# A change to a kernel

A Trainium2 kernel in raw Bass. Each change is traced through the code before it is run; then its result is given, and at the end why.

## The kernel

This version passes the check below. Parts that the changes do not touch are left out, as marked.

~~~python
from contextlib import ExitStack
import numpy as np
import concourse.bass as bass
from concourse import mybir
F32 = mybir.dt.float32
U32 = mybir.dt.uint32
BF16 = mybir.dt.bfloat16
ALU = mybir.AluOpType
ACT = mybir.ActivationFunctionType
AX_X = mybir.AxisListType.X
P = 128
T = 256
NB = 16
H = 16
# ... lines 15 to 25 left out
    def sb(self, name, shape, dt=F32):
        return self.ctx.enter_context(self.nc.sbuf_tensor(f"{self.name}_{name}", shape, dt))
# ... lines 28 to 39 left out
        self.engine, self.sem, self.n = engine, sem, 0
# ... lines 41 to 49 left out
        "earlier": scope.sb("earlier", [P, P]), "eps": scope.sb("eps", [P, 1]),
# ... lines 51 to 68 left out
def load(nc, scope, pairs):
    with Scope(nc, scope.name + "_load") as s:
        landed = s.sems("landed")
        with nc.Block() as block:
            @block.sync
            def _(sp):
                for dst, src in pairs:
                    sp.dma_start(dst, src, allow_slow_non_contiguous=True).then_inc(landed, 16)
                sp.wait_ge(landed, 16 * len(pairs))
# ... lines 78 to 80 left out
def gate_and_norm(nc, c, x, xn, s=None, g=None, gate=False, norm=True, out=None, affine=None):
# ... lines 82 to 84 left out
    with Scope(nc, "norm") as q:
# ... lines 86 to 92 left out
        def cols(k):
            return slice(k * W, (k + 1) * W)
# ... lines 95 to 164 left out
def load_padded_columns(nc, scope, pairs):
    with Scope(nc, scope.name + "_pad") as s:
        zeroed, landed = s.sems("zeroed landed")
        with nc.Block() as block:
            @block.gpsimd
            def _(pool):
                for i, (dst, _) in enumerate(pairs):
                    nc.gpsimd.memset(dst, 0.0).then_inc(zeroed, 1)
            @block.sync
            def _(sp):
                sp.wait_ge(zeroed, len(pairs))
                for dst, src in pairs:
                    v = src.rearrange("(j g d) -> g d j", j=4, g=4)
                    for g in range(4):
                        sp.dma_start(dst[32 * g:32 * g + 8, :], v[g], allow_slow_non_contiguous=True).then_inc(landed, 16)
                sp.wait_ge(landed, 64 * len(pairs))
        s.barrier()
def pad_heads(nc, dst, src):
    return nc.vector.tensor_copy(dst.rearrange("p j (g e) -> p (j g) e", g=4)[:, :, 0:8],
                                 src.rearrange("p (h d) -> p h d", d=8))
def l0_attention(nc, c, d, x, x_home, xn, s_out, scratch):
    WIN, HD, NG = 64, 8, 4
# ... lines 187 to 190 left out
    NS = NSEQ * NPAIR
    TOK = H * WIN
    with Scope(nc, "a0") as s:
# ... lines 194 to 199 left out
        band_rows = nc.dram_tensor("a0_band_rows", (2, 2, T, TOK), F32).ap()
        v = s.sb("v", [P, 2, 2, H, 32])
        A, B = s.sb("A", [P, NG, 4, NK]), s.sb("B", [P, NG, 4, 320])
# ... lines 203 to 205 left out
        with Scope(nc, "a0t") as t:
# ... lines 207 to 213 left out
            step, zeroed, table, landed = t.sems("step zeroed table landed")
            mm = t.sems("mm")
            with nc.Block() as block:
# ... lines 217 to 233 left out
                def _(sp):
                    for n in names + ["Wo"]:
                        sp.dma_start(w[n][:], d[n]).then_inc(landed, 16)
                    sp.dma_start(rel[:], d["relpos_tableT"]).then_inc(landed, 16)
                    sp.wait_ge(zeroed, 1)
                    for g in range(4):
                        sp.dma_start(wo[32 * g:32 * g + HD, :, :],
                                     d["Wo"].rearrange("(j g d) f -> g d j f", j=4, g=4)[g]).then_inc(landed, 16)
                    sp.wait_ge(landed, 16 * 10)
                @block.tensor
                def _(pe):
                    pe.wait_ge(landed, 16 * 10)
# ... lines 246 to 259 left out
                def _(dve):
                    link = Link(dve, step)
                    dve.wait_ge(zeroed, 1)
                    dve.wait_ge(landed, 16 * 10)
# ... lines 264 to 275 left out
                    for n, (a, bias, sum_) in enumerate((("k", "brk", "shift_k"), ("q", "brq", "shift_q"))):
# ... lines 277 to 279 left out
                        for g in range(4):
                            r = slice(32 * g, 32 * g + 32)
# ... lines 282 to 284 left out
                            link(nc.vector.tensor_tensor(rb[a][r, :, g, :], e,
                                                         rt[a][r, :, 0:1].broadcast_to([32, 4, WIN]), ALU.subtract))
            t.barrier()
        qT, kT = s.sb("qT", [P, NG, T]), s.sb("kT", [P, NG, T])
# ... lines 289 to 291 left out
        NL, NPR, NPT, NST = 4, 6, 4, 8
# ... lines 293 to 300 left out
        (proj_mm, q_kept, k_kept, lo_kept, hi_kept, v_kept, log_kept, y_kept, shifted, row_out, zeroed, masked, logit_mm,
         logits,         probs, tr_mm, pt_kept, pv_mm, o_kept, inverted, o_ready, x_back, key_cut, *ins_) = s.sems(
            "proj_mm q_kept k_kept lo_kept hi_kept v_kept log_kept y_kept shifted row_out zeroed masked logit_mm logits probs "
            "tr_mm pt_kept pv_mm o_kept inverted o_ready x_back key_cut key_in0 key_in1 key_in2 key_in3 query_in0 query_in1 query_in2 query_in3")
        key_in, query_in = ins_[:NG], ins_[NG:]
        tile = (slice(0, P), slice(P, NK))
        turned = (slice(0, T), slice(T, NK))
# ... lines 308 to 324 left out
        def toks(b):
            return slice(b * T, (b + 1) * T)
        with nc.Block() as block:
            @block.tensor
            def _(pe):
                def project(n):
# ... lines 331 to 340 left out
                    elif what in ("lo", "hi"):
                        kind, t = 1 - i // 2, i % 2
                        src, tab = ((qT, rb["k"]), (kT, rb["q"]))[kind]
                        pe.wait_ge((q_kept, k_kept)[kind], 2 * (b + 1))
                        for half in range(2):
                            j = 2 * (what == "hi") + half
                            ins = nc.tensor.matmul(pj[:, 0, half * T:(half + 1) * T], src[:, j, t * P:(t + 1) * P],
# ... lines 348 to 363 left out
                def logit(p):
# ... lines 365 to 369 left out
                    for t in range(2):
                        for i in range(2):
                            g = 2 * (p % 2) + i
                            r = slice(32 * g, 32 * g + 32)
                            nc.tensor.matmul(lb[:, 2 * (p % 2) + i, tile[t]], qA[r, b % 2, j, t * P:(t + 1) * P],
                                             kA[r, b % 2, j, 0:P * (t + 1)], start=t == 0, stop=False,
                                             tile_position=(32 * g, 0), skip_group_check=True)
                    pe.wait_ge(key_cut, p // 2 + 1)
                    for i in range(2):
                        dst, bh = lb[:, 2 * (p % 2) + i, :], B[:, j, 2 * (p % 2) + i, :]
                        nc.tensor.matmul(dst[:, 0:P], bh[:, 0:P], c["ident"][:], start=False, stop=False, is_transpose=True,
                                         skip_group_check=True)
                        nc.tensor.matmul(dst[0:64, P:2 * P], bh[:, P:P + 64], c["ident"][:], start=False, stop=False,
                                         is_transpose=True, skip_group_check=True)
                        nc.tensor.matmul(dst[:, 2 * P:NK], bh[:, 192:320], c["ident"][:], start=False, stop=True,
                                         is_transpose=True, skip_group_check=True).then_inc(logit_mm, 1)
                def transpose(p, i):
# ... lines 387 to 390 left out
                    src = pr[:, h % NPR, :]
                    nc.tensor.transpose(tb[:, i, 0:P], src[:, 0:P], c["ident"][:])
                    nc.tensor.transpose(tb[:, i, P:2 * P], src[:, P:2 * P], c["ident"][:])
                    nc.tensor.transpose(tb[:, i, 2 * P:NK], src[:, 2 * P:NK], c["ident"][:]).then_inc(tr_mm, 1)
                def weigh(p):
# ... lines 396 to 400 left out
                    for kt in range(2):
                        for i in range(2):
                            g = 2 * (p % 2) + i
                            ins = nc.tensor.matmul(ob[32 * g:32 * g + 32, 0, kt * P:T], v[:, b % 2, kt, 2 * (p % NPAIR) + i, :],
                                                   pt[:, (2 * p + i) % NPT, turned[kt]], start=kt == 0, stop=kt == 1,
                                                   tile_position=(0, 32 * g), skip_group_check=True)
# ... lines 407 to 424 left out
            def _(act):
                def keep(n):
# ... lines 427 to 430 left out
                    if what == "q":
                        if b:
                            act.wait_ge(shifted, 8 * b)
                        for half in range(2):
                            j = 2 * i + half
                            ins = nc.scalar.activation(qT[:, j, :], pj[:, 0, half * T:(half + 1) * T], ACT.Identity,
# ... lines 437 to 485 left out
            def _(dve):
# ... lines 487 to 502 left out
                def add_band(p, i):
                    h, j = 2 * p + i, (p % NPAIR) // 2
                    dve.wait_ge(logit_mm, h + 1)
# ... lines 506 to 533 left out
            def _(sp):
                def windows(b, j):
                    rows = band_rows[b % 2]
                    def window(kind, block, first, n):
                        base = rows[kind]
# ... lines 539 to 541 left out
                    if b:
                        sp.wait_ge(logit_mm, 2 * (NPAIR * (b - 1) + 2 * j + 2))
                    for dst, src in ((B[0:64, j, :, 0:P], window(1, 0, 0, P)),
# ... lines 545 to 547 left out
                        sp.dma_start(dst, src).then_inc(key_in[j], 16)
# ... lines 549 to 551 left out
                    for dst, src in ((A[0:64, j, :, 0:64], window(0, 0, 63, 64)),
# ... lines 553 to 555 left out
                        sp.dma_start(dst, src).then_inc(query_in[j], 16)
# ... lines 557 to 569 left out
                sp.wait_ge(logit_mm, 2 * NS)
# ... lines 571 to 573 left out
            def _(pool):
# ... lines 575 to 588 left out
                def shift(b, i):
                    if b >= 2:
                        pool.wait_ge(logit_mm, 2 * NPAIR * (b - 1))
                    for dst, src, kept, n in ((qA, qT, q_kept, "shift_q"), (kA, kT, k_kept, "shift_k")):
                        pool.wait_ge(kept, 2 * b + i + 1)
                        for j in (2 * i, 2 * i + 1):
                            nc.gpsimd.tensor_scalar(dst[:, b % 2, j, :], src[:, j, :], cols[n][:, j:j + 1], None,
# ... lines 596 to 622 left out
def l0_ffn(nc, c, d, xn, g_out):
    F, ST = 512, 9
    NF = F // P
    with Scope(nc, "f0") as s:
# ... lines 627 to 629 left out
        one = s.sb("one", [1, 1])
# ... lines 631 to 653 left out
        with Scope(nc, "f0b") as t:
# ... lines 655 to 661 left out
            with nc.Block() as block:
                @block.sync
                def _(sp):
                    for i in range(ST):
# ... lines 666 to 668 left out
                        for k, (name, st) in enumerate((("up_weights", i), ("down_weights", ST - 1 - i))):
                            sp.dma_start(wt[:, i % 2, k, :], d[name][st].rearrange("k r c -> (k r c)").unsqueeze(0)
                                         .broadcast_to([P, 2 * F])).then_inc(w_in[i % 2], 16)
                def stage(eng, link, i, k, src, dst, tm, st, flip):
                    rows = src.shape[0]
                    n, nb = 2 ** st, F // (2 * 2 ** st)
                    y = src.rearrange("p (m r n) -> p m r n", r=2, n=n)
                    o = dst.rearrange("p (m r n) -> p m r n", r=2, n=n)
                    w = wt[0:rows, i % 2, k, :].rearrange("p (m n r c) -> p m n r c", m=nb, n=n, r=2, c=2)
# ... lines 678 to 822 left out
def l1_ffn(nc, c, d, xn, g_out):
    SL, DQ, K = 64, 32, 2
    with Scope(nc, "f1") as s:
# ... lines 826 to 840 left out
        load(nc, s, [(w1[:], d["w1"].rearrange("(a p) n -> p a n", p=P)), (w2[:], d["w2"]), (slot[:], d["slot_initT"]),
# ... lines 842 to 847 left out
                     (tau[:], d["tau"].unsqueeze(0).broadcast_to([P, 1]))]
# ... lines 849 to 852 left out
        with Scope(nc, "f1t") as t:
            ps = t.banks("ps", 2)
            meaned, mm, step = t.sems("meaned mm step")
            with nc.Block() as block:
# ... lines 857 to 864 left out
                def _(dve):
# ... lines 866 to 874 left out
                    link(nc.vector.tensor_tensor(gh[:], ps[:, 0, 0:3 * SL].rearrange("p (a n) -> p a n", a=3),
                                                 bhh[:].unsqueeze(2).broadcast_to([P, 3, SL]), ALU.add))
# ... lines 877 to 893 left out
        A, B, C, D = ([bk[k][:, i, :] for k in range(K)] for i in range(4))
# ... lines 895 to 1091 left out
def l2_attention(nc, c, d, xn, s_out):
# ... lines 1093 to 1098 left out
    NS = NSEQ * NP2
    with Scope(nc, "a2") as s:
# ... lines 1101 to 1103 left out
        rows = nc.dram_tensor("a2_bias_rows", (H, P, T + P), F32).ap()
        load(nc, s, [(wqkv[:].rearrange("p m e -> p (m e)"), d["qkv"].rearrange("p m n e -> p (m n e)")),
                     (wo[:], d["out_w"].rearrange("n e x -> (n e) x").rearrange("(c p) x -> p c x", p=P))])
        with Scope(nc, "a2t") as t:
# ... lines 1108 to 1112 left out
            with nc.Block() as block:
# ... lines 1114 to 1122 left out
                def _(sp):
                    sp.dma_start(rb[:], d["rpe_bias"]).then_inc(in_, 16)
                    sp.wait_ge(ready, 1)
                    sp.dma_start(rows, rev[:].unsqueeze(1).broadcast_to([H, P, T + P])).then_inc(out_, 16)
                    sp.wait_ge(out_, 16)
                    for tile in range(2):
                        src = bass.AP(tensor=rows.tensor, offset=rows.offset + T - 1 - P * tile,
                                      ap=[[T + P - 1, P], [P * (T + P), H], [1, P * (tile + 1)]])
                        sp.dma_start(bias[:, :, P * tile:P * (2 * tile + 1)], src).then_inc(spread, 16)
                    sp.wait_ge(spread, 32)
            t.barrier()
        qT, kT = s.sb("qT", [P, NP2, T]), s.sb("kT", [P, NP2, T])
        v = s.sb("v", [P, 2, 2, H * HD])
        NL, NPR, NPT, NST = 4, 6, 4, 8
# ... lines 1137 to 1143 left out
        (proj_mm, qk_kept, v_kept, y_kept, logit_mm, logits, probs, inv, scaled, tr_mm, pt_kept, pv_mm, o_kept) = s.sems(
            "proj_mm qk_kept v_kept y_kept logit_mm logits probs inv scaled tr_mm pt_kept pv_mm o_kept")
        tile = (slice(0, P), slice(P, NK))
        turned = (slice(0, T), slice(T, NK))
# ... lines 1148 to 1163 left out
        def toks(b):
            return slice(b * T, (b + 1) * T)
        with nc.Block() as block:
            @block.tensor
            def _(pe):
# ... lines 1169 to 1188 left out
                def logit(p):
# ... lines 1190 to 1193 left out
                    for t in range(2):
                        for i in range(2):
                            r = slice(HD * i, HD * i + HD)
                            ins = nc.tensor.matmul(lb[:, 2 * (p % 2) + i, tile[t]], qT[r, j, t * P:(t + 1) * P],
                                                   kT[r, j, 0:P * (t + 1)], start=True, stop=True)
                            if t:
                                ins.then_inc(logit_mm, 1)
                def transpose(p, i):
# ... lines 1202 to 1205 left out
                    src = pr[:, h % NPR, :]
                    nc.tensor.transpose(tb[:, i, 0:P], src[:, 0:P], c["ident"][:])
                    nc.tensor.transpose(tb[:, i, P:2 * P], src[:, P:2 * P], c["ident"][:])
                    nc.tensor.transpose(tb[:, i, 2 * P:NK], src[:, 2 * P:NK], c["ident"][:]).then_inc(tr_mm, 1)
                def weigh(p):
# ... lines 1211 to 1215 left out
                    for kt in range(2):
                        for i in range(2):
                            o, col = ob[HD * i:HD * i + HD, 0, kt * P:T], HD * (2 * j + i)
                            ins = nc.tensor.matmul(o, v[:, b % 2, kt, col:col + HD], pt[:, (2 * p + i) % NPT, turned[kt]],
                                                   start=kt == 0, stop=kt == 1, skip_group_check=True)
# ... lines 1221 to 1236 left out
            def _(act):
                def keep(n):
                    _, _, what, b, i = jobs[n]
                    act.wait_ge(proj_mm, n + 1)
                    if what == "qk":
                        dst = (qT, kT)[i % 2][:, 2 * (i // 2):2 * (i // 2) + 2, :].rearrange("p j t -> p (j t)")
                        nc.scalar.activation(dst, pj[:, 0, :], ACT.Copy).then_inc(qk_kept, 1)
# ... lines 1244 to 1267 left out
            def _(dve):
# ... lines 1269 to 1276 left out
                def add_bias(p, i):
                    h, head = 2 * p + i, 2 * (p % NP2) + i
                    dve.wait_ge(logit_mm, h + 1)
                    if h >= NL:
                        dve.wait_ge(probs, 2 * (h - NL) + 2)
                    for t in range(2):
                        q = 2 * i + t
                        nc.vector.tensor_tensor_reduce(out=lg[:, h % NL, tile[t]], in0=lb[:, h % NL, tile[t]],
                                                       in1=bias[:, head, tile[t]], scale=-SC, scalar=3e38, op0=ALU.add,
                                                       op1=ALU.min,
                                                       accum_out=nmax[:, p % NST, q:q + 1]).then_inc(logits, 1)
                def turn(p, i):
                    h = 2 * p + i
                    dve.wait_ge(tr_mm, h + 1)
                    if h >= NPT:
                        dve.wait_ge(pv_mm, (h - NPT) // 2 + 1)
                    nc.vector.tensor_copy(pt[:, h % NPT, :], tb[:, i, 0:NK]).then_inc(pt_kept, 1)
                for n in at(-1, 1):
                    keep(n)
                for p in range(NS + 4):
                    for i in range(2):
                        if p < NS:
                            add_bias(p, i)
                        if i == 0 and 1 <= p < NS + 1:
                            dve.wait_ge(probs, 4 * p)
                            nc.vector.reciprocal(rinv[:, (p - 1) % NST, :], rsum[:, (p - 1) % NST, :]).then_inc(inv, 1)
                        if 2 <= p < NS + 2:
                            turn(p - 2, i)
                    for n in at(p, 1):
                        keep(n)
            @block.gpsimd
            def _(pool):
                for p in range(NS):
                    pool.wait_ge(inv, p + 1)
                    for i in range(2):
                        h = 2 * p + i
                        for t in range(2):
                            q = 2 * i + t
                            ins = nc.gpsimd.tensor_scalar(pr[:, h % NPR, tile[t]], pr[:, h % NPR, tile[t]],
                                                          rinv[:, p % NST, q:q + 1], None, ALU.mult)
                        ins.then_inc(scaled, 1)
        s.barrier()
def make_iota(nc, s, n):
    whole = s.sb("iota_int", [P, n], mybir.dt.int32)
    real = s.sb("iota", [P, n])
    with Scope(nc, "iota") as t:
        made, kept = t.sems("made kept")
        with nc.Block() as block:
            @block.gpsimd
            def _(pool):
                nc.gpsimd.iota(whole[:], pattern=[[1, n]], base=0, channel_multiplier=0).then_inc(made, 1)
            @block.vector
            def _(dve):
                dve.wait_ge(made, 1)
                nc.vector.tensor_copy(real[:], whole[:]).then_inc(kept, 1)
        t.barrier()
    return real
def l2_ffn_tables(n):
    half = P // 2
    freq = (1.0 / np.float32(10000.0) ** (np.arange(0, P, 2, dtype=np.float32) / np.float32(P))).astype(np.float32)
    ang = freq.astype(np.float64)[:, None] * np.arange(n)[None, :]
    co, si = np.cos(ang), np.sin(ang)
    both = [np.concatenate(v, 0) for v in ((co, co), (si, -si), (si, co))]
    assert both[0].shape == (2 * half, n)
    return np.stack(both, 1).astype(np.float32)
def relative_attention(nc, c, d, src, xa, out):
    HD, NG = 8, 4
    NPAIR = H // 2
    NSEQ = xa.shape[1] // T
    NS = NSEQ * NPAIR
    with Scope(nc, "r2") as s:
# ... lines 1348 to 1354 stand in the diff
        load(nc, s, [(wv[:], d["wv"]), (trig[:], d["trig"])])
        with Scope(nc, "r2t") as t:
            wp_ = {"wq": (t.sb("wq", [P, P]), wq), "wk": (t.sb("wk", [P, P]), wk)}
            zeroed, landed, padded = t.sems("zeroed landed padded")
            with nc.Block() as block:
                @block.gpsimd
                def _(pool):
                    for n in (wq, wk, wo, wpos, v):
                        nc.gpsimd.memset(n[:], 0.0)
                    nc.gpsimd.memset(pick[:], 0.0).then_inc(zeroed, 1)
                    pool.wait_ge(zeroed, 1)
                    nc.gpsimd.memset(v[:, :, :, :, HD:HD + 1], 1.0)
                    nc.gpsimd.affine_select(out=pick[:].rearrange("p (g e) -> p g e", g=4),
                                            in_=pick[:].rearrange("p (g e) -> p g e", g=4), compare_op=ALU.not_equal,
                                            fill=1.0, base=-HD, pattern=[[-32, 4], [0, 32]], channel_multiplier=1)
# ... lines 1370 to 1376 stand in the diff
                def _(sp):
                    for n in wp_:
                        sp.dma_start(wp_[n][0][:], d[n]).then_inc(landed, 16)
                    sp.wait_ge(zeroed, 1)
# ... lines 1381 to 1394 stand in the diff
        m = s.sb("turned_q", [P, 2, 2, T])
        g_ = s.sb("position_q", [P, NG_, T])
        pr, pt = s.sb("probs", [P, NPR, 2, T]), s.sb("probs_T", [P, NPT, 2, T])
        nmax = s.sb("neg_max", [P, NST, 2])
        o_raw, o_norm = s.sb("o_raw", [P, NG, T]), s.sb("o_norm", [P, NG, T])
        inv = s.sb("inv_sum", [P, 2, T])
        lb = s.banks("logits", 2)
        zb = s.banks("position", 2)
        tb = s.banks("transposed", 2)
        ob = s.banks("out", 1)
        pj = s.banks("project", 1)
        (proj_mm, q_kept, k_kept, v_kept, log_kept, y_kept, z_mm, m_ready, g_ready, logit_mm, maxed, probs, tr_mm, pt_lo,
         pt_hi, pv_mm, o_kept, inverted, o_ready) = s.sems(
            "proj_mm q_kept k_kept v_kept log_kept y_kept z_mm m_ready g_ready logit_mm maxed probs tr_mm pt_lo pt_hi pv_mm "
            "o_kept inverted o_ready")
        jobs = [(-1, "q", 0, 0), (-1, "k", 0, 0), (-1, "v", 0, 0)]
        for b in range(NSEQ + 1):
            here, ahead = b < NSEQ, b + 1 < NSEQ
            plan = {0: [("q", b, 1)] if here else [], 1: [("k", b, 1)] if here else [],
                    3: [("r", b - 1, 1)] if b else [], 4: [("q", b + 1, 0)] if ahead else [],
                    5: ([("k", b + 1, 0)] if ahead else []) + ([("y", b - 1, 0)] if b else []),
                    6: [("v", b + 1, 0)] if ahead else [], 7: [("r", b, 0)] if here else []}
            for g in sorted(plan):
                jobs += [(8 * b + g, *job) for job in plan[g]]
        last_step = jobs[-1][0]
        def done(n, what):
            return sum(1 for job in jobs[:n] if job[1] == what)
        def at(step):
            return [n for n, job in enumerate(jobs) if job[0] == step]
        def toks(b):
            return slice(b * T, (b + 1) * T)
        with nc.Block() as block:
            @block.tensor
            def _(pe):
                def project(n):
                    _, what, b, i = jobs[n]
                    if n:
                        last = jobs[n - 1][1]
                        pe.wait_ge({"q": q_kept, "k": k_kept, "v": v_kept, "r": log_kept, "y": y_kept}[last], done(n, last))
                    if what in "qk":
                        for half in range(2):
                            ins = nc.tensor.matmul(pj[:, 0, half * T:(half + 1) * T],
                                                   (wq if what == "q" else wk)[:, 2 * i + half, :], xa[:, toks(b)],
                                                   start=True, stop=True)
                    elif what == "v":
                        for t in range(2):
                            ins = nc.tensor.matmul(pj[:, 0, t * P:(t + 1) * P], xa[:, b * T + t * P:b * T + (t + 1) * P],
                                                   wv[:], start=True, stop=True)
                    elif what == "r":
                        pe.wait_ge(o_kept, NG * b + 2 * i + 2)
                        for half in range(2):
                            ins = nc.tensor.matmul(pj[:, 0, half * T:(half + 1) * T], pick[:], o_raw[:, 2 * i + half, :],
                                                   start=True, stop=True)
                    else:
                        pe.wait_ge(o_ready, 2 * (b + 1))
                        for j in range(NG):
                            ins = nc.tensor.matmul(pj[:, 0, 0:T], wo[:, j, :], o_norm[:, j, :], start=j == 0,
                                                   stop=j == NG - 1)
                    ins.then_inc(proj_mm, 1)
                def rows(p, i):
                    g = 2 * (p % 2) + i
                    return slice(32 * g, 32 * g + 32)
# ... lines 1457 to 1470 stand in the diff
                    if p:
                        pe.wait_ge(probs, 4 * p)
                    for t in range(2):
                        for i in range(2):
# ... lines 1475 to 1483 stand in the diff
                        ins.then_inc(logit_mm, 1)
                def transpose(p, i):
                    h = 2 * p + i
                    pe.wait_ge(probs, 2 * h + 2)
                    if p:
                        pe.wait_ge((pt_lo, pt_hi)[i], p)
                    for kt in range(2):
                        for t in range(2):
                            ins = nc.tensor.transpose(tb[:, i, kt * T + t * P:kt * T + (t + 1) * P],
                                                      pr[:, h % NPR, t, kt * P:(kt + 1) * P], c["ident"][:])
                    ins.then_inc(tr_mm, 1)
                def weigh(p):
                    b = p // NPAIR
                    pe.wait_ge(v_kept, b + 1)
                    pe.wait_ge(pt_lo, p + 1)
                    pe.wait_ge(pt_hi, p + 1)
                    if p >= 2:
                        pe.wait_ge(o_kept, p // 2)
                    for kt in range(2):
                        for i in range(2):
                            r = rows(p, i)
                            ins = nc.tensor.matmul(ob[r, 0, 0:T], v[:, b % 2, kt, 2 * (p % NPAIR) + i, :],
                                                   pt[:, (2 * p + i) % NPT, kt, :], start=kt == 0, stop=kt == 1,
                                                   tile_position=(0, r.start), skip_group_check=True)
                    ins.then_inc(pv_mm, 1)
                for n in at(-1):
                    project(n)
                position(0)
                position(1)
                for p in range(last_step + 1):
                    if p < NS:
                        logit(p)
                    if p + 2 < NS:
                        position(p + 2)
                    for n in at(p)[:1]:
                        project(n)
                    if 1 <= p < NS + 1:
                        transpose(p - 1, 0)
                        transpose(p - 1, 1)
                    if 2 <= p < NS + 2:
                        weigh(p - 2)
                    for n in at(p)[1:]:
                        project(n)
            @block.scalar
            def _(act):
                def keep(n):
                    _, what, b, i = jobs[n]
                    if what not in "qvr":
                        return
                    act.wait_ge(proj_mm, n + 1)
                    if what == "q":
                        nc.scalar.activation(qT[:, 2 * i:2 * i + 2, :].rearrange("p j t -> p (j t)"), pj[:, 0, :], ACT.Copy,
                                             scale=8.0 ** -0.5).then_inc(q_kept, 1)
                    elif what == "v":
                        nc.scalar.activation(v[:, b % 2, :, :, 0:HD],
                                             pj[:, 0, 0:T].rearrange("p (t h e) -> p t h e", t=2, h=H),
                                             ACT.Copy).then_inc(v_kept, 1)
                    else:
                        if b or i:
                            act.wait_ge(o_ready, 2 * b + i)
                        nc.scalar.activation(inv[:].rearrange("p j t -> p (j t)"), pj[:, 0, :], ACT.Ln).then_inc(log_kept, 1)
                        act.wait_ge(log_kept, 2 * b + i + 1)
                        nc.scalar.activation(inv[:], inv[:], ACT.Exp, scale=-1.0).then_inc(inverted, 1)
                def keep_o(k):
                    act.wait_ge(pv_mm, 2 * k + 2)
                    if k >= NG:
                        act.wait_ge(o_ready, (k - NG) // 2 + 1)
                    nc.scalar.activation(o_raw[:, k % NG, :], ob[:, 0, 0:T], ACT.Copy).then_inc(o_kept, 1)
                def exps(p, i):
                    h = 2 * p + i
                    act.wait_ge(maxed, h + 1)
                    if h >= NPR:
                        act.wait_ge(tr_mm, h - NPR + 1)
                    for t in range(2):
                        nc.scalar.activation(pr[:, h % NPR, t, :], lb[:, i, t * T:(t + 1) * T], ACT.Exp,
                                             bias=nmax[:, h % NST, t:t + 1]).then_inc(probs, 1)
                def turn(p):
                    h = 2 * p
                    act.wait_ge(tr_mm, h + 1)
                    if p >= 2:
                        act.wait_ge(pv_mm, p - 1)
                    nc.scalar.activation(pt[:, h % NPT, :, :].rearrange("p k t -> p (k t)"), tb[:, 0, :],
                                         ACT.Copy).then_inc(pt_lo, 1)
                for n in at(-1):
                    keep(n)
                for p in range(last_step + 1):
                    if p >= 4 and p % 2 == 0 and p // 2 - 2 < NS // 2:
                        keep_o(p // 2 - 2)
                    if p < NS:
                        exps(p, 0)
                        exps(p, 1)
                    for n in at(p)[:1]:
                        keep(n)
                    if 1 <= p < NS + 1:
                        turn(p - 1)
                    for n in at(p)[1:]:
                        keep(n)
            @block.gpsimd
            def _(pool):
                def norm(b, i):
                    pool.wait_ge(inverted, 2 * b + i + 1)
                    if b:
                        pool.wait_ge(y_kept, b)
# ... lines 1587 to 1599 stand in the diff
                        norm(p // 8 - 1, 1)
            @block.vector
            def _(dve):
                def keep(n):
                    _, what, b, i = jobs[n]
                    if what not in "ky":
                        return
                    dve.wait_ge(proj_mm, n + 1)
                    if what == "k":
                        nc.vector.tensor_copy(kT[:, 2 * i:2 * i + 2, :].rearrange("p j t -> p (j t)"),
                                              pj[:, 0, :]).then_inc(k_kept, 1)
# ... lines 1611 to 1623 stand in the diff
                    if h >= NST:
                        dve.wait_ge(probs, 2 * (h - NST) + 2)
                    nc.vector.tensor_reduce(out=nmax[:, h % NST, :], in_=lb[:, i, :].rearrange("p (t k) -> p t k", t=2),
                                            axis=AX_X, op=ALU.max, negate=True).then_inc(maxed, 1)
                def turn(p):
                    h = 2 * p + 1
                    dve.wait_ge(tr_mm, h + 1)
                    if p >= 2:
                        dve.wait_ge(pv_mm, p - 1)
                    nc.vector.tensor_copy(pt[:, h % NPT, :, :].rearrange("p k t -> p (k t)"), tb[:, 1, :]).then_inc(pt_hi, 1)
                for n in at(-1):
                    keep(n)
                rotate(0)
                rotate(1)
                for p in range(last_step + 1):
                    if p < NS:
                        maximum(p, 0)
                        maximum(p, 1)
                    if p + 2 < NS:
                        rotate(p + 2)
                    for n in at(p)[:1]:
                        keep(n)
                    if 1 <= p < NS + 1:
                        turn(p - 1)
                    for n in at(p)[1:]:
                        keep(n)
        s.barrier()
def top_experts(nc, link, m8, idx, idf, iota, chosen, score, k):
    link(nc.vector.max(m8, score))
    link(nc.vector.max_index(idx, m8, score))
    link(nc.vector.tensor_copy(idf, idx))
    link(nc.vector.tensor_scalar(chosen, iota, idf[:, 0:1], None, ALU.is_equal))
    for i in range(1, k):
        link(nc.vector.scalar_tensor_tensor(out=chosen, in0=iota, scalar=idf[:, i:i + 1], in1=chosen,
                                            op0=ALU.is_equal, op1=ALU.add))
def relu_experts(nc, c, d, src, x2, out):
    E, TOPK = 32, 4
    with Scope(nc, "m2") as s:
        keys, vals = s.sb("keys", [P, E, P]), s.sb("values", [P, E, P])
        selw = s.sb("sel_w", [P, E])
        load(nc, s, [(keys[:], d["keys"].rearrange("e p n -> p e n")), (vals[:], d["values"].rearrange("e p n -> p e n")),
                     (selw[:], d["sel_w"])])
        iota = make_iota(nc, s, E)
        tile_x = s.sb("x", [P, T])
        sel, chosen, gate = s.sb("scores", [P, 2, E]), s.sb("chosen", [P, 2, E]), s.sb("gate", [P, 2, E])
        m8, idx, idf = s.sb("top8", [P, 2, 8]), s.sb("idx", [P, 2, 8], U32), s.sb("idx_f", [P, 2, 8])
        NH = 4
        hs = s.sb("hidden", [P, NH, T])
        acc = s.sb("acc", [P, 2, P])
        hp = s.banks("h", 3)
        op = s.banks("o", 3)
        sp_ = s.banks("scores", 1)
        fin = s.banks("final", 1)
        copied, sel_mm, scored, step, gated, h_mm, h_act, o_mm, added, acc_mm = s.sems(
            "copied sel_mm scored step gated h_mm h_act o_mm added acc_mm")
        with nc.Fori(0, x2.shape[1] // T) as b:
            with nc.Block() as block:
                @block.tensor
                def _(pe):
                    pe.wait_ge(copied, 1)
                    for t in range(2):
                        nc.tensor.matmul(sp_[:, 0, t * E:(t + 1) * E], tile_x[:, t * P:(t + 1) * P], selw[:], start=True,
                                         stop=True).then_inc(sel_mm, 1)
                    for e in range(E + 2):
                        if e < E:
                            if e >= 3:
# ... lines 1690 to 1717 left out
                def _(dve):
# ... lines 1719 to 1736 left out
                    nc.vector.tensor_tensor(out[:, tokens(b)], src[:, tokens(b)], fin[:, 0, 0:T], ALU.add)
# ... lines 1738 to 1747 left out
def l3_attention(nc, c, d, xn, s_out, spare):
    DI, NS, DR, KC = 256, 16, 64, 4
# ... lines 1750 to 1756 left out
    HALF = P // 2
    normed = s_out
    with Scope(nc, "a3") as s:
        vec = s.sb("vectors", [P, 2])
        scratch = nc.dram_tensor("a3_b_c_rows", (2, 2, NS, T), F32).ap()
# ... lines 1762 to 1766 left out
        for x, w in zip(DIRS, W):
            pairs += [(w["in"][:], d[x + "_in_wT"]), (w["conv"][:], d[x + "_conv_wT"].rearrange("(o k) e -> o k e", o=1).broadcast_to([P, KC, DI])),
# ... lines 1769 to 1774 left out
        def two(name, shape, dt=F32):
# ... lines 1776 to 1795 left out
        (u_mm, z_mm, low_mm, b_mm, dt_mm, dtuT_mm, half_mm, dbu_mm, y_mm, yzd_mm, out_mm, tx_sb, u_act, z_raw, z_sb, low_sb, b_sb,
         dt_raw, dt_exp, dt_log, dtuT_sb, yzd_sb, dA_sb, bc_st, scanned, hc_dve, gated, summed, diag_sb, dt_sb, dtu_sb,
         hc_pool) = s.sems(
            "u_mm z_mm low_mm b_mm dt_mm dtuT_mm half_mm dbu_mm y_mm yzd_mm out_mm tx_sb u_act z_raw z_sb low_sb b_sb "
# ... lines 1800 to 1825 left out
        def cols(U):
            return slice(U // 2 * W2, (U // 2 + 1) * W2)
# ... lines 1828 to 1830 left out
        with nc.Block() as block:
            @block.tensor
            def _(pe):
# ... lines 1834 to 1836 left out
                def u_proj(N, k, taps):
# ... lines 1838 to 1842 left out
                    for i in taps:
                        sh = KC - 1 - i
                        ins = mm(by_seq(pj[:, k, :])[:, :, sh:], W[N % 2]["conv"][:, i, k * P:(k + 1) * P],
                                 by_seq(source(N))[:, :, 0:T - sh], start=sh == 0, stop=i == 0, skip_group_check=True)
                    if taps[-1] == 0:
                        ins.then_inc(u_mm, 1)
                def turn_back(V, k):
# ... lines 1850 to 1853 left out
                    for q in range(2):
                        for tc in range(TC):
                            src = zs[V % 2][:, q, tc * DI + k * P:tc * DI + (k + 1) * P]
                            if V % 2 == 0:
                                to = (q * TC + tc) * P
                                ins = mm(pj[:, k, to:to + P], src, c["ident"][:], start=True, stop=True, is_transpose=True)
                            else:
                                to = (q * TC + TC - 1 - tc) * P
                                ins = mm(pj[:, k, to:to + P], src, flip[:], start=True, stop=True)
# ... lines 1863 to 1903 left out
                def z_proj(N, q):
# ... lines 1905 to 1913 left out
                    ins.then_inc(z_mm, 1)
                def drive(g, second):
# ... lines 1916 to 1925 left out
                    for tc in range(TC):
                        for half in range(2):
                            k = 1 - half if second else half
                            rows = slice(HALF * half, HALF * (half + 1))
                            dst = db[:, 2 * (g % 2) + k, :].rearrange("p (n t) -> p n t", n=2)
                            ins = mm(dst[:, :, tc * P + HALF * half:tc * P + HALF * (half + 1)],
                                     dtuT[U % 2][rows, q, tc, k * P:(k + 1) * P], diag[rows, M % NDIAG, q * TC + tc, :, rows],
                                     start=True, stop=True, tile_position=(HALF * half, 0), skip_group_check=True)
                            if tc == TC - 1:
                                ins.then_inc(dbu_mm if second else half_mm, 1)
                def sum_states(g):
                    U, j = g // STEPS, g % STEPS
                    m, q = j // 2, j % 2
                    if m == 0:
                        if U:
                            pe.wait_ge(gated, 2 * (U - 1) + q + 1)
                        for tc in range(TC):
                            for k in range(NK):
                                mm(yT[:, q, tc * DI + k * P:tc * DI + (k + 1) * P],
                                   u[:, k, q * T + tc * P:q * T + (tc + 1) * P], D_diag[U % 2][:, k, :], start=tc == k == 0,
                                   stop=False, skip_group_check=True)
                    for k in range(NK):
                        pe.wait_ge((hc_dve, hc_pool)[k], g + 1)
                        for n in range(2):
                            for tc in range(TC):
                                ins = mm(yT[:, q, tc * DI + k * P:tc * DI + (k + 1) * P],
                                         h[:, (NK * g + k) % NH, n, tc * P:(tc + 1) * P], c["ident"][:], start=False,
                                         stop=m == NPAIR - 1 and n == 1, is_transpose=True, skip_group_check=True)
# ... lines 1954 to 1965 left out
                for g in range(LAST + 1):
                    U, j = g // STEPS, g % STEPS
                    N, V = U + 1, U - 1
# ... lines 1969 to 1998 left out
            def _(act):
                ac = nc.scalar.activation
                def reverse(N):
                    if N >= 3:
                        act.wait_ge(z_mm, 2 * (N - 2) + 2)
# ... lines 2004 to 2043 left out
                def take_z(N, q):
                    act.wait_ge(z_mm, 2 * N + q + 1)
# ... lines 2046 to 2075 left out
                for g in range(LAST + 1):
                    U, j = g // STEPS, g % STEPS
                    N, V = U + 1, U - 1
# ... lines 2079 to 2106 left out
            def _(sp):
# ... lines 2108 to 2111 left out
                def read_c(g):
# ... lines 2113 to 2116 left out
                    rows = scratch[U % 2, q:q + 1, 2 * m:2 * m + 2, :]
                    sp.dma_start(Cs[:, g % NCS, :, :], rows.broadcast_to([P, 2, T])).then_inc(c_rd[g % NCS], 16)
# ... lines 2119 to 2125 left out
            def _(pool):
                tt = nc.gpsimd.tensor_tensor
                def spread_diagonal(M):
# ... lines 2129 to 2132 left out
                    src = Bt[U % 2][:, m, :, :].rearrange("p q (n o) -> p (q n) o", o=1)
                    nc.gpsimd.affine_select(out=diag[:, M % NDIAG, :, :, :].rearrange("p q n t -> p (q n) t"),
                                            in_=src.broadcast_to([P, 4 * TC, P]), compare_op=ALU.is_equal, fill=0.0, base=0,
# ... lines 2136 to 2169 left out
            def _(dve):
# ... lines 2171 to 2194 left out
                for g in range(LAST + 1):
                    U, j = g // STEPS, g % STEPS
                    V = U - 1
# ... lines 2198 to 2209 left out
def l3_ffn(nc, c, d, xn, g_out):
# ... lines 2211 to 2218 left out
    with Scope(nc, "f3") as s:
# ... lines 2220 to 2230 left out
        both = s.sb("chosen_both", [P, NT, E])
# ... lines 2232 to 2238 left out
        NX, NH, NXT, NG = 3, 3, 2, 4
# ... lines 2240 to 2255 left out
        def slots(rows, e):
            return rows[e * CAP:(e + 1) * CAP, :].rearrange("(p t) f -> p t f", t=PER)
        with nc.Block() as block:
            @block.tensor
            def _(pe):
                mm = nc.tensor.matmul
                pe.wait_ge(router_in, 32)
                for n in range(NT):
                    tok = xn[:, n * P:(n + 1) * P]
                    ins = mm(op[:, 0, n * E:(n + 1) * E], tok, rw[:], start=True, stop=True, skip_group_check=True)
# ... lines 2266 to 2330 left out
            def _(act):
                act.dma_start(rw[:], d["router_w"]).then_inc(router_in, 16)
                act.dma_start(rb[:], d["router_b"].rearrange("(a n) -> a n", a=1).broadcast_to([P, E])).then_inc(router_in, 16)
# ... lines 2334 to 2380 left out
            def _(dve):
# ... lines 2382 to 2384 left out
                def per_tile(v):
                    return v.unsqueeze(2).broadcast_to([P, NT, E])
                def per_expert(v):
                    return v.unsqueeze(1).broadcast_to([P, NT, E])
# ... lines 2389 to 2451 left out
                def take(i):
                    e, t, n = chunks[i]
                    dve.wait_ge(o_mm, i + 1)
                    if i < NSH:
                        tok = slice(t * P, (t + n) * P)
# ... lines 2457 to 2467 left out
                def add(m):
                    dve.wait_ge(back_mm, 4 * m + 4)
                    tok = slice(4 * m * P, (4 * m + 4) * P)
# ... lines 2471 to 2482 left out
            def _(sp):
                for dst, src in ((wg[:, E, :], d["sw_gate"]), (wu[:, E, :], d["sw_up"]),
# ... lines 2485 to 2489 left out
                    sp.dma_start(dst, src).then_inc(loaded, 16)
# ... lines 2491 to 2549 left out
~~~

## The check

Each version is built for the chip and then run in the instruction-level simulator with its race detector on. The run must end, and the outputs must be finite and agree with the reference within bounds. A version can fail by a data race, a semaphore race, a deadlock, NaN or inf, wrong values, a read of memory that it has not written, or a refusal by the build. The simulator fills memory that was never written with NaN and refuses most reads of bytes that still belong to an earlier tile. The race detector takes semaphore waits and drains, with what follows from them, as order. Queue order serves between TensorE's matmuls and transposes, except in the row-tile case below; on another engine it does not order a compute instruction's write after an earlier compute instruction's read, whatever the distance. It also counts as data races, when nothing orders them, two engines on one PSUM bank and 32-partition quadrant, reads included; two matmuls from different row tiles of one tiling mode into one bank and quadrant; and two Pool instructions in which different Q7 cores both read or both write the same 16 partitions, the cores being counted from each operand's start partition. A wait on an engine's compute instruction covers its earlier compute instructions. Most reads of SBUF or PSUM bytes last written under another tensor's name are refused, padding included.

## Change 1, to the kernel above

~~~diff
--- before.py
+++ after.py
@@ -1348,7 +1348,7 @@
         wv = s.sb("wv", [P, P])
         wq, wk = s.sb("wq_padded", [P, NG, P]), s.sb("wk_padded", [P, NG, P])
         wo = s.sb("wo_padded", [P, NG, P])
-        wpos = s.sb("wpT_padded", [P, NG, 2, P])
+        wpos = s.sb("wpT_padded", [P, NG, P])
         trig = s.sb("trig", [P, 3, T])
         pick = s.sb("pick_sum", [P, P])
         v = s.sb("v", [P, 2, 2, H, 32])
@@ -1370,7 +1370,7 @@
                 @block.vector
                 def _(dve):
                     dve.wait_ge(zeroed, 1)
-                    dve.wait_ge(landed, 16 * 18)
+                    dve.wait_ge(landed, 16 * 10)
                     for n in wp_:
                         pad_heads(nc, wp_[n][1][:], wp_[n][0][:]).then_inc(padded, 1)
                 @block.sync
@@ -1381,14 +1381,11 @@
                     pos = d["wpT"].rearrange("(j g d) f -> g d j f", j=4, g=4)
                     for g in range(4):
                         rows = slice(32 * g, 32 * g + HD)
-                        sp.dma_start(wpos[rows, :, 0, :], pos[g]).then_inc(landed, 16)
-                        for i in range(2):
-                            sp.dma_start(wpos[rows, :, 1, 64 * i:64 * i + 64],
-                                         pos[g][:, :, 64 - 64 * i:128 - 64 * i]).then_inc(landed, 16)
+                        sp.dma_start(wpos[rows, :, :], pos[g]).then_inc(landed, 16)
                     for g in range(4):
                         sp.dma_start(wo[32 * g:32 * g + HD, :, :],
                                      d["wo"].rearrange("(j g d) f -> g d j f", j=4, g=4)[g]).then_inc(landed, 16)
-                    sp.wait_ge(landed, 16 * 18)
+                    sp.wait_ge(landed, 16 * 10)
             t.barrier()
         qT, kT = s.sb("qT", [P, NG, T]), s.sb("kT", [P, NG, T])
         NG_, NPR, NPT, NST = 6, 4, 4, 8
@@ -1457,14 +1454,13 @@
                 def position(p):
                     b, j = p // NPAIR, (p % NPAIR) // 2
                     pe.wait_ge(q_kept, 2 * b + j // 2 + 1)
-                    if p:
-                        pe.wait_ge(m_ready, 2 * p)
-                    for k in range(2):
-                        for i in range(2):
-                            r = rows(p, i)
-                            ins = nc.tensor.matmul(zb[:, i, k * T:(k + 1) * T], wpos[r, j, k, :], qT[r, j, :], start=True,
-                                                   stop=True, tile_position=(r.start, 0), skip_group_check=True)
-                    ins.then_inc(z_mm, 1)
+                    if p >= 2:
+                        pe.wait_ge(m_ready, 3 * (p - 1))
+                    for i in range(2):
+                        r = rows(p, i)
+                        ins = nc.tensor.matmul(zb[:, i, (p % 2) * T:(p % 2 + 1) * T], wpos[r, j, :], qT[r, j, :], start=True,
+                                               stop=True, tile_position=(r.start, 0), skip_group_check=True)
+                        ins.then_inc(z_mm, 1)
                 def logit(p):
                     b, j = p // NPAIR, (p % NPAIR) // 2
                     pe.wait_ge(k_kept, 2 * b + j // 2 + 1)
@@ -1475,9 +1471,9 @@
                             r = rows(p, i)
                             nc.tensor.matmul(lb[:, i, t * T:(t + 1) * T], qT[r, j, t * P:(t + 1) * P], kT[r, j, :],
                                              start=t == 0, stop=False, tile_position=(r.start, 0), skip_group_check=True)
+                    pe.wait_ge(g_ready, p + 1)
                     for i in range(2):
                         h = 2 * p + i
-                        pe.wait_ge(g_ready, h + 1)
                         for t in range(2):
                             ins = nc.tensor.matmul(lb[:, i, t * T:(t + 1) * T], g_[:, h % NG_, t * P:(t + 1) * P],
                                                    trig[:, 2, :], start=False, stop=t == 1, skip_group_check=True)
@@ -1587,13 +1583,13 @@
                     nc.gpsimd.tensor_tensor(o_norm[:, 2 * i:2 * i + 2, :], o_raw[:, 2 * i:2 * i + 2, :], inv[:],
                                             ALU.mult).then_inc(o_ready, 1)
                 for p in range(last_step + 1):
-                    for i in range(2):
-                        h = 2 * p + i
-                        if p < NS:
-                            pool.wait_ge(m_ready, h + 1)
-                            if h >= NG_:
-                                pool.wait_ge(logit_mm, h - NG_ + 1)
-                            nc.gpsimd.tensor_tensor(g_[:, h % NG_, :], m[:, i, 0, :], m[:, i, 1, :], ALU.add).then_inc(g_ready, 1)
+                    h = 2 * p
+                    if p < NS:
+                        pool.wait_ge(m_ready, 3 * p + 3)
+                        if h >= NG_:
+                            pool.wait_ge(logit_mm, h - NG_ + 2)
+                        nc.gpsimd.tensor_tensor(g_[:, h % NG_:h % NG_ + 2, :], m[:, 0, :, :], m[:, 1, :, :],
+                                                ALU.add).then_inc(g_ready, 1)
                     if p >= 10 and p % 8 == 2:
                         norm(p // 8 - 1, 0)
                     if p >= 13 and p % 8 == 5:
@@ -1611,13 +1607,14 @@
                     else:
                         nc.vector.tensor_tensor(out[:, toks(b)], src[:, toks(b)], pj[:, 0, 0:T], ALU.add).then_inc(y_kept, 1)
                 def rotate(p):
-                    dve.wait_ge(z_mm, p + 1)
-                    for i in range(2):
-                        h = 2 * p + i
-                        if p:
-                            dve.wait_ge(g_ready, h - 1)
-                        nc.vector.tensor_tensor(m[:, i, :, :], zb[:, i, :].rearrange("p (k t) -> p k t", k=2),
-                                                trig[:, 0:2, :], ALU.mult).then_inc(m_ready, 1)
+                    dve.wait_ge(z_mm, 2 * p + 2)
+                    if p:
+                        dve.wait_ge(g_ready, p)
+                    z = zb[:, :, (p % 2) * T:(p % 2 + 1) * T]
+                    for k, dst, src in ((0, slice(0, P), slice(0, P)), (1, slice(0, 64), slice(64, P)),
+                                        (1, slice(64, P), slice(0, 64))):
+                        nc.vector.tensor_tensor(m[dst, k, :, :], z[src], trig[dst, k, :].unsqueeze(1).broadcast_to(
+                            [dst.stop - dst.start, 2, T]), ALU.mult).then_inc(m_ready, 1)
                 def maximum(p, i):
                     h = 2 * p + i
                     dve.wait_ge(logit_mm, h + 1)
~~~

### Trace

1. The diff, hunk by hunk.
- Hunk 1: `wpos` shrinks from [P, NG, 2, P] to [P, NG, P].
- Hunk 2: VectorE waits `landed` at 160 instead of 288.
- Hunk 3: the half-swapped copies of `wpT` are removed; SP waits `landed` at 160.
- Hunk 4: `position(p)` writes one matmul per bank `zb[:, i]`, column half `p % 2`; `z_mm` rises twice a step; the `m_ready` wait becomes `3 * (p - 1)` from p = 2.
- Hunk 5: `logit` waits `g_ready` once, at `p + 1`.
- Hunk 6: Pool adds `m[:, 0]` and `m[:, 1]` into two slots of `g_` in one instruction.
- Hunk 7: `rotate` issues three multiplies from `zb` into `m`, now indexed [partition, k, i, T], two with partitions shifted by 64.

2. `landed`. The SP block issues 2 loads for `wp_`, 4 for `wpos` and 4 for `wo`: 10 DMAs, 160 in all. Both waits ask for `16 * 10`, the full count, so no partial sum meets them. `wpos[rows, :, :]` is [8, 4, 128], and `pos[g]` is (d, j, f) = [8, 4, 128]. The pad rows come from Pool's memset, and `sp.wait_ge(zeroed, 1)` precedes the loads. The removed DMAs carried no wait.

3. Counts per step: `z_mm` +2, `m_ready` +3, `g_ready` +1, `logit_mm` +2 (one per i in the loop that ends `ins.then_inc(logit_mm, 1)`). With H = 16, NPAIR is 8; the line fixing NSEQ's input is left out.
- `rotate(p)` waits `z_mm >= 2p + 2`: p = 0 gives 2, p = 1 gives 4, the last gives 2·NS, which `position(NS - 1)` reaches.
- Pool waits `m_ready >= 3p + 3`: 3, 6, up to 3·NS, all three multiplies of `rotate(p)`.
- `logit(p)` waits `g_ready >= p + 1`, the add of step p.
Each semaphore has one incrementing engine and each target is reached.

4. Slots of `g_` (NG_ = 6). h = 2p gives `h % 6` = 0, 2, 4, 0, so the slice `h % NG_:h % NG_ + 2` ends at 6 at most. At p = 3, h = 6, slots 0 and 1 were last read by `logit(0)` for heads 0 and 1. The wait is `logit_mm >= 6 - 6 + 2 = 2`, both heads. At p = 10, h = 20, slots 2 and 3, last read at p = 7 (heads 14, 15), wait 16. That is closed.

5. `m` has a single generation. `rotate(p)` overwrites it after `dve.wait_ge(g_ready, p)`, the add of step p − 1, which is the previous reader. That add waited for `m_ready >= 3p`, so the writes of `rotate(p - 1)` are ordered before as well. Within one `rotate` the three outputs are disjoint: `m[0:128, 0]`, `m[0:64, 1]`, `m[64:128, 1]`. Together they fill all of `m` before the first Pool read. The Pool add has both inputs and its output starting at partition 0, so each core keeps its own 16 partitions.

6. Values. The old k = 1 product held, at output partition f, the projection for column (f + 64) mod 128, from the swapped weights. The new code reads `z[64:128]` into `m[0:64, 1]` times `trig[0:64, 1]`, and `z[0:64]` into `m[64:128, 1]` times `trig[64:128, 1]`. This is the same product. The Pool sum gives `g_[:, h + i] = m[:, 0, i] + m[:, 1, i]`, as before.

7. Operand legality. Each multiply has one PSUM tensor input and one SBUF input, and the Trainium skill, "PSUM — Partial Sum Buffer", allows at most one tensor input from PSUM. The inputs start at different partitions (64 and 0). The Trainium skill, "VectorE: DVE Perf Modes", states the refusal and the hang for two SBUF inputs with different starts; here only `trig` is in SBUF. Whether the builder accepts a 64-partition PSUM read shifted against its output, the Trainium skill does not say; this stays open as a small risk of refusal. `z[src]` is [64, 2, 256], stepping one bank along dim 1, and matches the broadcast shape.

8. TensorE writes into `zb`. Each matmul writes 256 fp32 columns, half of a 512-column bank, on all 128 partitions (`wpos[r, j, :]` has 128 columns). `start=True` clears bits only, and nothing accumulates in `zb`, so the other half keeps its data. The row tile is `r.start = 32 * (2 * (p % 2) + i)`.
- `position(0)`: bank 0 from row tile 0, bank 1 from row tile 32.
- `position(1)`: bank 0 from row tile 64, bank 1 from row tile 96.
Is anything but queue order between them? `position(0)` and `position(1)` are issued back to back. `position(1)` has `pe.wait_ge(q_kept, 2 * b + j // 2 + 1)` with b = 0, j = 0, so the value 1, the same as for p = 0; that increment comes from ScalarE's copy of job 0 and precedes both. The old `pe.wait_ge(m_ready, 2 * p)` stood here at value 2 and ordered `position(1)` after `rotate(0)`, and so after `position(0)`. The new guard `if p >= 2` skips it. Two 32-row matmuls from row tiles 0 and 64 write bank 0 in all four quadrants with no semaphore between them. The check counts this pair as a race, and the PSUM page names the same case as a collision that software must separate.

9. TensorE against VectorE on `zb`. `rotate(0)` starts at `z_mm >= 2` and reads columns 0:256 of both banks on all 128 partitions. `position(1)` writes columns 256:512 of the same two banks. It raises `z_mm` to 3 and 4, which `rotate(0)` does not wait for, and it does not wait for `m_ready`. Different columns of one bank and quadrant still count as a conflict between two engines, so this pair is unordered too.

10. Later trips. `position(2)` waits `m_ready >= 3`, covering `rotate(0)` only, and writes half 0. It follows `logit(0)`, whose waits are `k_kept` and `g_ready >= 1`, again reaching back to `rotate(0)`. `rotate(1)` reads half 1 of the same banks after `z_mm >= 4` and `g_ready >= 1`; neither side waits for the other. At p = 10 the wait is 27, covering `rotate(8)`, and `logit(8)` waits `g_ready >= 9`, also `rotate(8)`; `rotate(9)` is free to overlap. The same holds up to `position(NS - 1)` against `rotate(NS - 2)`.

11. Deadlock. `rotate(1)` needs `g_ready >= 1`, which needs `m_ready >= 3` from `rotate(0)`. `logit(0)` needs `g_ready >= 1`. `maximum(0, i)` follows `rotate(1)` and needs `logit_mm`. `rotate(2)` needs `z_mm >= 6` from `position(2)` and `g_ready >= 2` from `rotate(1)`. `logit(1)` needs `g_ready >= 2`. Each wait points to an earlier step; moving the `g_ready` wait out of the i loop in `logit` closes no cycle.

12. Weighing. Counts, slots, values and progress close in steps 2 to 6 and 11. A refusal of the partition-shifted multiply is possible but rests on no stated rule. The faults on `zb` are unordered on every schedule: first the row-tile pair of `position(0)` and `position(1)` on bank 0, then `rotate(0)` reading the banks that `position(1)` writes, and the same overlap on each later step. The forecast is a data race reported as a PSUM bank conflict on `zb` at the start of the main block of `relative_attention`.

Verdict before the run: it fails with a data race (chance of passing: 4 in 100).

### Result

The version failed with a data race.

~~~text
PsumBankConflict: PSUM bank conflict (core 0): PE WRITE(r2_22246_position_psum) and the earlier PE WRITE(r2_22246_position_psum) both use PSUM bank 2, partitions 0-31, and nothing orders them: the earlier instruction is PE instruction #6002 and engine PE is only synchronized with PE instructions through #5999. PSUM collision: two Tensor Engine matmuls from different row tiles (stationary operands at SBUF partitions 0 and 64, tiling mode 32x128) write the same PSUM bank quadrant (partitions 0-127 and 0-127) without ordering. The PE array runs different row tiles of one tiling mode concurrently; on trn2 this is NRT error 1004 (PSUM_COLLISION) at 4 or more fp32 columns per matmul and silently wrong sums at 1-2 columns.
Prior Instruction I-22351 :  PE Matmult wait:S[r2_22246_q_kept]>=1 out=[dt.float32@r2_22246_position_psum_set:[[1024, 128], [1, 256]]] in=[dt.float32@r2_22246_qT_set:[[1024, 32], [1, 256]], dt.float32@r2_22246_wpT_padded_set:[[512, 32], [1, 128]]] start_tensor_calc=True stop_tensor_calc=True tile_size=(32, 128) tile_position=(0, 0)  update:S[r2_22246_z_mm]++1
Current Instruction I-22354 :  PE Matmult wait:S[r2_22246_q_kept]>=1 out=[dt.float32@r2_22246_position_psum_set+256:[[1024, 128], [1, 256]]] in=[dt.float32@r2_22246_qT_set+65536:[[1024, 32], [1, 256]], dt.float32@r2_22246_wpT_padded_set+32768:[[512, 32], [1, 128]]] start_tensor_calc=True stop_tensor_calc=True tile_size=(32, 128) tile_position=(64, 0)  update:S[r2_22246_z_mm]++1
~~~

## Trying a fix

Step 8 found this pair: PE #6002 (I-22354, row tile 64) is `position(1)`, and I-22351 (row tile 0) is `position(0)`, both in bank 2. Steps 9 and 10 extend it to `rotate`. Waiting for `3 * p` from p = 1 separates both; all eight PSUM banks are allocated.

~~~diff
--- before.py
+++ after.py
@@ -1455,6 +1455,6 @@
                     b, j = p // NPAIR, (p % NPAIR) // 2
                     pe.wait_ge(q_kept, 2 * b + j // 2 + 1)
-                    if p >= 2:
-                        pe.wait_ge(m_ready, 3 * (p - 1))
+                    if p:
+                        pe.wait_ge(m_ready, 3 * p)
                     for i in range(2):
                         r = rows(p, i)
~~~

`position(p)` now follows all three multiplies of `rotate(p - 1)`, which waited for both matmuls of `position(p - 1)`, so both kinds of conflict on `zb` close. `rotate(1)` still needs only `position(1)` and the add of step 0, and later waits also point backwards, so no cycle appears. The single wait and the halved weights stay. The main remaining risk is the multiply from PSUM partition 64 to partition 0, which the first fault may have hidden. Passing is likely. Chance of passing: 90 in 100.

The patched version passed the check.

The pass confirms that the new wait closes both overlaps on `zb`; the patched version was not run on a chip. It cures the fault. It gives up overlap between `position(p + 1)` and `rotate(p)`, so the alternating column halves stay but separate nothing. The try's "PE #6002 (I-22354, row tile 64)" is false: the message gives #6002 to the earlier instruction, I-22351, from row tile 0.

## Why change 1 failed

The message and the Trainium skill, "PSUM — Partial Sum Buffer", agree: writes from different row tiles of one tiling mode into one bank and quadrant need ordering by software beyond queue order. Before the change, `pe.wait_ge(m_ready, 2 * p)` under `if p:` gave it. A chip would likely be harmed: the page reports error 1004 at 4 or more fp32 columns, and these matmuls write 256.

The trace in hindsight. Step 8 decided it, and step 9 holds as well. Step 10 overreaches where `NSEQ` is 3 or more, and step 12 repeats it with "each later step": at loop step 8b + 5, with b at least 1 and another sequence ahead, the `y` projection waits for `k_kept` of the `k` job just before it, and VectorE makes that copy after `rotate(8b + 7)`, so `position(8b + 8)` is ordered after that `rotate`. Step 7 left open whether the build takes the partition-shifted multiplies; it accepted them and the patched version keeps them, which settles the refusal doubt and supports the values of step 6 in the simulator only. The overlaps of TensorE with VectorE in step 9, and in step 10 apart from that case, follow from the waits, but the run stopped before it could show one.

To carry over. When a change double-buffers inside one PSUM bank by column halves and relaxes a TensorE wait by one step, list the bank, quadrant and row tile of each consecutive matmul and of each reader. Disjoint columns do not separate two row tiles of one tiling mode or two engines; where they share a bank and quadrant, order by a semaphore chain or a drain must remain between them, including on the first trips that a guard such as `if p >= 2` skips.
